# A change to a kernel

A Trainium2 kernel in raw Bass. Each change is traced through the code before it is run; then its result is given, and at the end why.

## The inputs

From the reference program:

~~~python
kernel_name = 'mk_conv_preact_d2_conv_nchw256_r2_41809a'
~~~

The reference program's inputs, by name, type and shape:

~~~text
x: float32 [16, 128, 32, 32]
L0_conv_g1: float32 [128]
L0_conv_w_qkv: float32 [384, 128]
L0_conv_mem_kv: float32 [2, 4, 32, 4]
L0_conv_w_out: float32 [128, 128]
L0_conv_b_out: float32 [128]
L0_conv_g2: float32 [128]
L1_conv_expert_weight: float32 [3, 128, 128, 3, 3]
L1_conv_rconv_w: float32 [16, 128]
L1_conv_rconv_b: float32 [16]
L1_conv_fc_w: float32 [384, 256]
L1_conv_fc_b: float32 [384]
~~~

## The kernel

This version passes the check below. Parts that the changes do not touch are left out, as marked.

~~~python
from contextlib import ExitStack
import concourse.bass as bass
from concourse import mybir
F32 = mybir.dt.float32
F32R = mybir.dt.float32r
ALU = mybir.AluOpType
ACT = mybir.ActivationFunctionType
AX = mybir.AxisListType
def attention_condconv_kernel(
    nc: bass.Bass,
    x: bass.AP,
    g1: bass.AP,
    w_qkv: bass.AP,
    mem_kv: bass.AP,
    w_out: bass.AP,
    b_out: bass.AP,
    g2: bass.AP,
    expert_weight: bass.AP,
    rconv_w: bass.AP,
    rconv_b: bass.AP,
    fc_w: bass.AP,
    fc_b: bass.AP,
    out: bass.AP,
):
    B, C, H, W = x.shape
    N = H * W
    NT = N // 128
    _, HEADS, DH, MEM = mem_kv.shape
    HID = HEADS * DH
    K, CO, _, KH, KW = expert_weight.shape
    TAPS = KH * KW
    RC = rconv_w.shape[0]
    SP = 4
    CELL = (H // SP) * (W // SP)
    RF = RC * SP * SP
    GC = C // 32
    HH = H // 2
    QKV = 3 * HID
    VEXT = HID + 2
    GN_EPS, NORM_MIN = 1e-5, 1e-12
    assert C == 128 and HID == 128 and CO == 128 and HH * W == 512 and RF <= 512 and B % 2 == 0
    x_d = x.rearrange("b c h w -> b c (h w)")
    out_d = out.rearrange("b c h w -> b c (h w)")
    ctx = ExitStack()
    with ctx:
        def sb(name, shape, dt=F32):
            return ctx.enter_context(nc.sbuf_tensor(name, shape, dt))
        def psum(name, shape):
            return ctx.enter_context(nc.psum_tensor(name, shape, F32))
        def sem(name):
            return ctx.enter_context(nc.semaphore(name))
        ident = sb("ident", [128, 128])
        ones = sb("ones", [128, 128])
        ones_r = sb("ones_r", [128, 128], F32R)
        group_avg = sb("group_avg", [128, 128])
        head_mask = sb("head_mask", [128, 128])
        minus_half = sb("minus_half", [128, NT])
        wqkv_raw = sb("wqkv_raw", [128, 3, C])
        wqkv_t = sb("wqkv_t", [128, QKV])
        wqkv_hi = sb("wqkv_hi", [128, QKV], F32R)
        wqkv_lo = sb("wqkv_lo", [128, QKV], F32R)
        wout_raw = sb("wout_raw", [128, HID])
        wout_t = sb("wout_t", [128, C])
# ... lines 64 to 72 left out
        expert_raw = sb("expert_raw", [128, K, C * TAPS])
# ... lines 74 to 80 left out
        nmean = [sb(f"nmean{p}", [128, 2]) for p in range(2)]
        dev = sb("dev", [128, 2])
        spread = sb("spread", [128, 2])
        gvar = sb("gvar", [128, 2])
        rstd = [sb(f"rstd{p}", [128, 2]) for p in range(2)]
        xa = [sb(f"xa{p}", [128, N]) for p in range(2)]
        stats1 = sb("stats1", [128, 2, 6])
        shift1 = [sb(f"shift1_{p}", [128, 1]) for p in range(2)]
        x1 = sb("x1", [128, N])
        x1_sq = sb("x1_sq", [128, N])
        x1_hi = sb("x1_hi", [128, N], F32R)
        x1_lo = sb("x1_lo", [128, N], F32R)
        ssq1_sum = sb("ssq1_sum", [128, NT])
        ssq1 = sb("ssq1", [128, NT])
        scale1 = sb("scale1", [128, NT])
        qkv = sb("qkv", [128, NT, QKV + 2])
        k_max_part = sb("k_max_part", [128, HID])
        k_max = sb("k_max", [128, 1])
        k_diag = sb("k_diag", [128, 128], F32R)
# ... lines 100 to 102 left out
        q_exp = sb("q_exp", [128, NT * HEADS, DH])
        q_sum = sb("q_sum", [128, NT * HEADS])
        q_rsum = sb("q_rsum", [128, NT * HEADS])
        k_rsum = sb("k_rsum", [128, 1])
        context = sb("context", [128, HID])
        context_t = sb("context_t", [128, HID])
        q_t = [sb(f"q_t{p}", [128, N]) for p in range(2)]
        mix = [sb(f"mix{p}", [128, C]) for p in range(2)]
        xb = [sb(f"xb{p}", [128, N]) for p in range(2)]
        y_sq = sb("y_sq", [128, N])
        ssq2_sum = sb("ssq2_sum", [128, NT])
        ssq2 = sb("ssq2", [128, NT])
        scale2 = sb("scale2", [128, NT])
        y_scaled = sb("y_scaled", [128, NT, C])
        x2 = [sb(f"x2_{p}", [128, N]) for p in range(2)]
        stats2 = sb("stats2", [128, 2, 6])
        pooled = sb("pooled", [128, SP * SP])
        pooled_c = sb("pooled_c", [128, SP * SP])
        pooled_n = sb("pooled_n", [128, SP * SP])
# ... lines 122 to 129 left out
        gate = sb("gate", [128, K])
        gate_n = sb("gate_n", [128, K])
        w_first = sb("w_first", [128, TAPS * CO])
        w_second = sb("w_second", [128, TAPS * CO])
        w_full = sb("w_full", [128, TAPS * CO])
        w_hi = [sb(f"w_hi{p}", [128, TAPS, CO], F32R) for p in range(2)]
        w_lo = [sb(f"w_lo{p}", [128, TAPS, CO], F32R) for p in range(2)]
        img_hi = [sb(f"img_hi{p}", [128, H, W], F32R) for p in range(2)]
        img_lo = [sb(f"img_lo{p}", [128, H, W], F32R) for p in range(2)]
        result = [sb(f"result{p}", [128, N]) for p in range(2)]
        ps_conv = [psum(f"ps_conv{h}", [128, 512]) for h in range(2)]
        ps_qkv = [psum(f"ps_qkv{h}", [128, 512]) for h in range(2)]
        ps_y = psum("ps_y", [128, 1024])
        ps_att = psum("ps_att", [128, 512])
        ps_stat = psum("ps_stat", [128, 512])
        consts_loaded = sem("consts_loaded")
        late_consts_loaded = sem("late_consts_loaded")
        experts_loaded = sem("experts_loaded")
        pool_zeros = sem("pool_zeros")
        pool_consts = sem("pool_consts")
        setup_pe = sem("setup_pe")
        setup_dve = sem("setup_dve")
        setup_act = sem("setup_act")
        expert_tiles = sem("expert_tiles")
        experts_ready = sem("experts_ready")
        xa_loaded = [sem(f"xa_loaded{p}") for p in range(2)]
        xb_loaded = [sem(f"xb_loaded{p}") for p in range(2)]
        stored = [sem(f"stored{p}") for p in range(2)]
        stats1_done = sem("stats1_done")
        meanvar1_done = sem("meanvar1_done")
        shift1_done = sem("shift1_done")
        gmean_ps = sem("gmean_ps")
        nmean_done = sem("nmean_done")
        dev_done = sem("dev_done")
        spread_done = sem("spread_done")
        gvar_ps = sem("gvar_ps")
        gvar_done = sem("gvar_done")
        rstd_done = sem("rstd_done")
# ... lines 168 to 170 left out
        ssq1_sum_done = sem("ssq1_sum_done")
# ... lines 172 to 204 left out
        ssq2_sum_done = sem("ssq2_sum_done")
# ... lines 206 to 230 left out
        img_hi_done = sem("img_hi_done")
        img_lo_done = sem("img_lo_done")
        conv_ps = sem("conv_ps")
        result_done = sem("result_done")
        def tile(t):
            return slice(128 * t, 128 * t + 128)
        def half(h):
            return slice(512 * h, 512 * h + 512)
        def image(flat):
            return flat.rearrange("p (h w) -> p h w", w=W)
        def within(b):
            return not isinstance(b, int) or b < B
        def past(b, n):
            return not isinstance(b, int) or b >= n
        def slot_count(b, p):
            return 8 * (b - p) + 16
        OLDEST = 4
        STEPS = B + OLDEST
        FIRST, LAST = OLDEST + 2, B - 2
        def run_steps(eng, step):
            for t in range(-1, FIRST):
                step(t, t % 2)
            with eng.Fori(FIRST, LAST - 1, 2) as i:
                step(i, FIRST % 2)
                step(i + 1, 1 - FIRST % 2)
            for t in range(LAST, STEPS):
                step(t, t % 2)
        GAP = 3
        def columns(j):
            if not isinstance(j, int):
                return slice(0, 2)
            return slice(0 if j < B else 1, 2 if j >= GAP else 1)
        def turn(part, t, p, age):
            j = t - age
            if not isinstance(j, int) or 0 <= j < B + GAP:
                part(j, (p - age) % 2)
        def do(part, t, p, age, *args):
            b = t - age
            if not isinstance(b, int) or 0 <= b < B:
                part(b, (p - age) % 2, *args)
        block = ctx.enter_context(nc.Block())
        @block.sync
        def _(sp):
            def load_xa(b, p):
                if past(b, 2):
                    sp.wait_ge(x1_done, b - 1)
                    sp.wait_ge(x1_hi_done, b - 1)
                sp.dma_start(xa[p][:, :], x_d[b]).then_inc(xa_loaded[p], 16)
            def load_xb(b, p):
                if past(b, 2):
                    sp.wait_ge(x2_done, b - 1)
                sp.dma_start(xb[p][:, :], x_d[b]).then_inc(xb_loaded[p], 16)
            def store(b, p):
                sp.wait_ge(result_done, 2 * (b + 1))
                sp.dma_start(out_d[b], result[p][:, :]).then_inc(stored[p], 16)
            def load_constants():
                sp.dma_start(wqkv_raw[:, :, :], w_qkv.rearrange("(s o) c -> o s c", s=3)).then_inc(consts_loaded, 16)
                sp.dma_start(g1_c[:, :], g1.rearrange("(c a) -> c a", a=1)).then_inc(consts_loaded, 16)
                sp.dma_start(mem_c[:, :, :], mem_kv.rearrange("s h d m -> (h d) s m")).then_inc(consts_loaded, 16)
                sp.dma_start(wout_raw[:, :], w_out).then_inc(consts_loaded, 16)
                sp.dma_start(bias_raw[:, :], b_out.rearrange("(a c) -> a c", a=1).to_broadcast((128, C))).then_inc(consts_loaded, 16)
                sp.dma_start(rconv_raw[:, :], rconv_w).then_inc(consts_loaded, 16)
            def load_late_constants():
                sp.dma_start(g2_c[:, :], g2.rearrange("(c a) -> c a", a=1)).then_inc(late_consts_loaded, 16)
                sp.dma_start(rconv_bias[:, :], rconv_b.rearrange("(a r) -> a r", a=1).to_broadcast((128, RC))).then_inc(late_consts_loaded, 16)
                sp.dma_start(fc[:, :, :], fc_w.rearrange("(k c) j -> c k j", k=K)).then_inc(late_consts_loaded, 16)
                sp.dma_start(fc_bias[:, :], fc_b.rearrange("(k c) -> c k", k=K), allow_slow_non_contiguous=True).then_inc(late_consts_loaded, 16)
                sp.dma_start(expert_raw[:, :, :], expert_weight.rearrange("k o c i j -> o k (c i j)")).then_inc(experts_loaded, 16)
            def step(t, p):
                if isinstance(t, int) and t == 0:
                    load_constants()
                if isinstance(t, int) and t == 1:
                    load_late_constants()
                do(load_xa, t, p, -1)
                do(load_xb, t, p, 2)
                do(store, t, p, 4)
            run_steps(sp, step)
            for p in range(2):
                sp.wait_ge(stored[p], 16 * (B // 2))
        CONSTS, LATE_CONSTS = 16 * 6, 16 * 4
        EXPERT_FILLS = K * -(-TAPS // 4)
        @block.gpsimd
        def _(pool):
            nc.gpsimd.memset(ident[:, :], 0.0)
            nc.gpsimd.memset(group_avg[:, :], 1.0 / GC)
            nc.gpsimd.memset(head_mask[:, :], float(DH) ** -0.5)
            nc.gpsimd.memset(memv_t[:, :], 1.0)
            nc.gpsimd.memset(qkv[:, :, QKV:QKV + 2], 1.0)
            nc.gpsimd.memset(ones[:, :], 1.0).then_inc(pool_zeros, 1)
            pool.wait_ge(pool_zeros, 1)
            nc.gpsimd.affine_select(out=ident[:, :], in_=ident[:, :], compare_op=ALU.not_equal, fill=1.0,
                                    base=0, pattern=[[-1, 128]], channel_multiplier=1)
            for mask, size in ((group_avg, GC), (head_mask, DH)):
                blocks = mask[:, :].rearrange("p (g j) -> p g j", j=size)
                nc.gpsimd.affine_select(out=blocks, in_=blocks, compare_op=ALU.is_ge, fill=0.0, base=0,
                                        pattern=[[-size, 128 // size], [0, size]], channel_multiplier=1)
            nc.gpsimd.memset(minus_half[:, :], -0.5).then_inc(pool_zeros, 1)
            pool.wait_ge(pool_zeros, 2)
            for mask, size in ((group_avg, GC), (head_mask, DH)):
                blocks = mask[:, :].rearrange("p (g j) -> p g j", j=size)
                last = nc.gpsimd.affine_select(out=blocks, in_=blocks, compare_op=ALU.is_ge, fill=0.0, base=size - 1,
                                               pattern=[[size, 128 // size], [0, size]], channel_multiplier=-1)
            last.then_inc(pool_consts, 1)
            def inverse_deviations(j, p):
                pool.wait_ge(gvar_done, j + 1)
                if past(j, 2) and within(j - 2):
                    pool.wait_ge(x1_hi_done, j - 1)
                    pool.wait_ge(x1_done, j - 1)
                if past(j, 2 + GAP):
                    pool.wait_ge(gate_n_done, j - 1 - GAP)
                c = columns(j)
                nc.gpsimd.tensor_tensor(rstd[p][:, c], gvar[:, c], minus_half[:, c], ALU.pow).then_inc(rstd_done, 1)
            def gn1_shift(b, p):
                pool.wait_ge(rstd_done, b + 1)
                nc.gpsimd.tensor_tensor(shift1[p][:, :], nmean[p][:, 0:1], rstd[p][:, 0:1], ALU.mult).then_inc(shift1_done, 1)
            def normalise1(b, p):
                pool.wait_ge(xa_loaded[p], slot_count(b, p))
                if past(b, 1):
                    pool.wait_ge(x1_lo_done, b)
                    pool.wait_ge(x_t_ps, 2 * b)
                pool.wait_ge(shift1_done, b + 1).then_inc(x1_started, 1)
                nc.gpsimd.tensor_scalar(x1[:, :], xa[p][:, :], rstd[p][:, 0:1], shift1[p][:, :], ALU.mult, ALU.add).then_inc(x1_done, 1)
            def low1(b, p):
                pool.wait_ge(x1_done, b + 1)
                pool.wait_ge(x1_hi_done, b + 1)
                if past(b, 1):
                    pool.wait_ge(qkv_ps, NT * b)
                nc.gpsimd.tensor_tensor(x1_lo[:, :], x1[:, :], x1_hi[:, :].bitcast(F32), ALU.subtract).then_inc(x1_lo_done, 1)
            def rms1(b, p):
                pool.wait_ge(ssq1_done, b + 1)
                if past(b, 1):
                    pool.wait_ge(qkv_done, NT * b)
                nc.gpsimd.tensor_tensor(scale1[:, :], ssq1[:, :], minus_half[:, :], ALU.pow).then_inc(scale1_done, 1)
            def q_normalise(b, p):
                pool.wait_ge(q_rsum_done, b + 1)
                nc.gpsimd.tensor_tensor(q_exp[:, :, :], q_exp[:, :, :],
                                        q_rsum[:, :].unsqueeze(2).to_broadcast((128, NT * HEADS, DH)),
                                        ALU.mult).then_inc(q_norm_done, 1)
            def rms2(b, p):
                pool.wait_ge(ssq2_done, b + 1)
                if past(b, 1):
                    pool.wait_ge(y_scaled_done, b)
                nc.gpsimd.tensor_tensor(scale2[:, :], ssq2[:, :], minus_half[:, :], ALU.pow).then_inc(scale2_done, 1)
            def pooled_normalise(b, p):
                if not past(b, 1):
                    pool.wait_ge(setup_dve, 1)
                pool.wait_ge(pooled_c_done, b + 1)
                pool.wait_ge(rstd_done, b + GAP + 1)
                nc.gpsimd.tensor_tensor(pooled_n[:, :], pooled_c[:, :], rstd[(p + GAP) % 2][:, 1:2].to_broadcast((128, SP * SP)), ALU.mult).then_inc(pooled_n_done, 1)
            def routing_products(b, p):
                pool.wait_ge(pooled_n_done, b + 1)
                if past(b, 1):
                    pool.wait_ge(route_y_ps, b)
                nc.gpsimd.tensor_tensor(route_prod[:, :, :],
                                        rconv_t[:, :].unsqueeze(2).to_broadcast((128, RC, SP * SP)),
                                        pooled_n[:, :].unsqueeze(1).to_broadcast((128, RC, SP * SP)),
                                        ALU.mult).then_inc(route_prod_done, 1)
            def filters_low(b, p):
                pool.wait_ge(w_full_done, b + 1)
                pool.wait_ge(w_hi_done, b + 1)
                if past(b, 2):
                    pool.wait_ge(conv_ps, 2 * (b - 1))
                nc.gpsimd.tensor_tensor(w_lo[p][:, :, :].rearrange("p t o -> p (t o)"), w_full[:, :],
                                        w_hi[p][:, :, :].bitcast(F32).rearrange("p t o -> p (t o)"),
                                        ALU.subtract).then_inc(w_lo_done, 1)
            def step(t, p):
                turn(inverse_deviations, t, p, 1)
                do(pooled_normalise, t, p, 4)
                do(routing_products, t, p, 4)
                do(gn1_shift, t, p, 1)
                do(rms1, t, p, 2)
                do(rms2, t, p, 3)
                do(normalise1, t, p, 1)
                do(filters_low, t, p, 4)
                do(q_normalise, t, p, 2)
                do(low1, t, p, 1)
            run_steps(pool, step)
        @block.scalar
        def _(act):
            act.wait_ge(pool_zeros, 1)
            nc.scalar.activation(ones_r[:, :], ones[:, :], ACT.Copy).then_inc(setup_act, 1)
            act.wait_ge(setup_dve, 1)
            nc.scalar.activation(wqkv_hi[:, :], wqkv_t[:, :], ACT.Copy).then_inc(setup_act, 1)
            def squares1(b, p, h):
                act.wait_ge(x_t_ps, 2 * b + h + 1)
                if past(b, 1):
                    act.wait_ge(ssq1_done, b)
                    act.wait_ge(ssq1_sum_done, 2 * b)
                for t in range(NT // 2 * h, NT // 2 * (h + 1)):
                    last = nc.scalar.activation(x1_sq[:, tile(t)], ps_qkv[h][:, tile(t % (NT // 2))], ACT.Square,
                                                accum_out=ssq1_sum[:, t:t + 1])
                last.then_inc(ssq1_sum_done, 1)
            def high1(b, p):
                act.wait_ge(shift1_done, b + 1)
                act.wait_ge(xa_loaded[p], slot_count(b, p))
                if past(b, 1):
                    act.wait_ge(qkv_ps, NT * b)
                    act.wait_ge(x1_lo_done, b)
                nc.scalar.activation(x1_hi[:, :], xa[p][:, :], ACT.Identity, bias=shift1[p][:, :], scale=rstd[p][:, 0:1]).then_inc(x1_hi_done, 1)
            def qkv_evacuate(b, p, t):
                if t == 0:
                    act.wait_ge(scale1_done, b + 1)
                    if past(b, 1):
                        act.wait_ge(k_sub_done, b)
                        act.wait_ge(q_sub_done, b)
                        act.wait_ge(context_ps, b)
                act.wait_ge(qkv_ps, NT * b + t + 1)
                nc.scalar.activation(qkv[:, t, 0:QKV], ps_qkv[t % 2][:, 0:QKV], ACT.Copy, scale=scale1[:, t:t + 1]).then_inc(qkv_done, 1)
            def memk_exponent(b, p):
                act.wait_ge(memk_sub_done, b + 1)
                nc.scalar.activation(memk_exp[:, :], memk_exp[:, :], ACT.Exp).then_inc(memk_exp_done, 1)
            def k_exponent(b, p):
                act.wait_ge(k_sub_done, b + 1)
                nc.scalar.activation(k_exp[:, :, :], k_exp[:, :, :], ACT.Exp).then_inc(k_exp_done, 1)
            def q_exponent(b, p):
                act.wait_ge(q_sub_done, b + 1)
                nc.scalar.activation(q_exp[:, :, :], q_exp[:, :, :], ACT.Exp).then_inc(q_exp_done, 1)
            def context_evacuate(b, p):
                act.wait_ge(context_t_ps, b + 1)
                if past(b, 1):
                    act.wait_ge(mix_ps, b)
                nc.scalar.activation(context_t[:, :], ps_att[:, 0:HID], ACT.Copy).then_inc(context_t_done, 1)
            def q_evacuate(b, p, h):
                if past(b, 2):
                    act.wait_ge(y_ps, b - 1)
                act.wait_ge(q_t_ps, 2 * b + h + 1)
                nc.scalar.activation(q_t[p][:, half(h)], ps_qkv[h][:, :], ACT.Copy).then_inc(q_t_done, 1)
            def squares2(b, p):
                act.wait_ge(y_ps, b + 1)
                if past(b, 1):
                    act.wait_ge(ssq2_done, b)
                    act.wait_ge(ssq2_sum_done, b)
                for t in range(NT):
                    last = nc.scalar.activation(y_sq[:, tile(t)], ps_y[:, tile(t)], ACT.Square, accum_out=ssq2_sum[:, t:t + 1])
                last.then_inc(ssq2_sum_done, 1)
            def image_high(b, p):
                act.wait_ge(nmean_done, b + GAP + 1)
                if past(b, 2):
                    act.wait_ge(conv_ps, 2 * (b - 1))
                nc.scalar.activation(img_hi[p][:, :, :], image(x2[p][:, :]), ACT.Identity, bias=nmean[(p + GAP) % 2][:, 1:2]).then_inc(img_hi_done, 1)
            def gate_exponent(b, p):
                act.wait_ge(route_zr_done, b + 1)
                nc.scalar.activation(route_e[:, :], route_zr[:, :], ACT.Exp, scale=-1.0).then_inc(route_e_done, 1)
            def filters_first(b, p):
                if not past(b, 1):
                    act.wait_ge(experts_ready, EXPERT_FILLS)
                act.wait_ge(gate_n_done, b + 1)
                if past(b, 1):
                    act.wait_ge(w_second_done, b)
                nc.scalar.activation(w_first[:, :], experts[:, 0, :], ACT.Copy, scale=gate_n[:, 0:1]).then_inc(w_first_done, 1)
            def filters_high(b, p):
                act.wait_ge(w_full_done, b + 1)
                if past(b, 2):
                    act.wait_ge(conv_ps, 2 * (b - 1))
                nc.scalar.activation(w_hi[p][:, :, :].rearrange("p t o -> p (t o)"), w_full[:, :], ACT.Copy).then_inc(w_hi_done, 1)
            def experts_evacuate():
                n = 0
                for k in range(K):
                    for first in range(0, TAPS, 4):
                        taps = min(4, TAPS - first)
                        act.wait_ge(expert_tiles, n + 1)
                        last = nc.scalar.activation(experts[:, k, first * CO:(first + taps) * CO],
                                                    ps_conv[n % 2][:, 0:taps * CO], ACT.Copy).then_inc(experts_ready, 1)
                        n += 1
            def step(t, p):
                do(squares2, t, p, 3)
                do(qkv_evacuate, t, p, 2, 0)
                do(qkv_evacuate, t, p, 2, 1)
                do(gate_exponent, t, p, 4)
                do(qkv_evacuate, t, p, 2, 2)
                do(qkv_evacuate, t, p, 2, 3)
                do(filters_first, t, p, 4)
                do(qkv_evacuate, t, p, 2, 4)
                do(qkv_evacuate, t, p, 2, 5)
                do(qkv_evacuate, t, p, 2, 6)
                do(qkv_evacuate, t, p, 2, 7)
                do(filters_high, t, p, 4)
                do(q_exponent, t, p, 2)
                do(memk_exponent, t, p, 2)
                do(k_exponent, t, p, 2)
                if isinstance(t, int) and t == 2:
                    experts_evacuate()
                do(high1, t, p, 1)
                do(q_evacuate, t, p, 2, 0)
                do(context_evacuate, t, p, 2)
                do(q_evacuate, t, p, 2, 1)
                do(image_high, t, p, 3)
                do(squares1, t, p, 1, 0)
                do(squares1, t, p, 1, 1)
            run_steps(act, step)
        @block.vector
        def _(dve):
# ... lines 523 to 539 left out
            def gn1_stats(b, p):
                dve.wait_ge(xa_loaded[p], slot_count(b, p))
                if past(b, 1):
                    dve.wait_ge(meanvar1_done, b)
                for h in range(2):
                    last = v.bn_stats(stats1[:, h, :], xa[p][:, half(h)])
                last.then_inc(stats1_done, 1)
            def gn1_aggregate(b, p):
                if past(b, 1):
                    dve.wait_ge(gmean_ps, b)
                    dve.wait_ge(spread_done, b)
                dve.wait_ge(stats1_done, b + 1).then_inc(stats1_read, 1)
                v.bn_aggr(meanvar[:, 0, :], stats1[:, :, :].rearrange("p h s -> p (h s)")).then_inc(meanvar1_done, 1)
# ... lines 553 to 561 left out
            def differences(j, p):
                dve.wait_ge(nmean_done, j + 1)
                c = columns(j)
                v.tensor_tensor(dev[:, c], meanvar[:, c, 0], nmean[p][:, c], ALU.add).then_inc(dev_done, 1)
            def spreads(j, p):
                dve.wait_ge(dev_done, j + 1)
                if past(j, 1):
                    dve.wait_ge(gvar_ps, j)
                c = columns(j)
                for i in range(c.start, c.stop):
                    last = v.scalar_tensor_tensor(spread[:, i:i + 1], dev[:, i:i + 1], dev[:, i:i + 1], meanvar[:, i, 1:2], ALU.mult, ALU.add)
                last.then_inc(spread_done, 1)
            def variances(j, p):
                dve.wait_ge(gvar_ps, j + 1)
                if past(j, 1):
                    dve.wait_ge(rstd_done, j)
                c = columns(j)
                v.tensor_scalar(gvar[:, c], ps_stat[:, c], GN_EPS, None, ALU.add).then_inc(gvar_done, 1)
            def rms1(b, p):
                dve.wait_ge(ssq1_sum_done, 2 * (b + 1))
                if past(b, 1):
                    dve.wait_ge(scale1_done, b)
                v.tensor_scalar(ssq1[:, :], ssq1_sum[:, :], 1.0 / C, NORM_MIN ** 2 / C, ALU.mult, ALU.max).then_inc(ssq1_done, 1)
            def k_partial_max(b, p):
                dve.wait_ge(qkv_done, NT * (b + 1))
                if past(b, 1):
                    dve.wait_ge(k_part_ps, b)
                v.tensor_reduce(k_max_part[:, :], qkv[:, :, HID:2 * HID].rearrange("p t c -> p c t"), AX.X, ALU.max).then_inc(k_part_done, 1)
            def k_maximum(b, p):
                dve.wait_ge(k_part_ps, b + 1)
                if past(b, 1):
                    dve.wait_ge(k_diag_done, b)
                v.tensor_reduce(k_max[:, :], ps_att[:, 0:128], AX.X, ALU.max).then_inc(k_max_done, 1)
            def k_diagonal(b, p):
                dve.wait_ge(k_max_done, b + 1)
                if past(b, 1):
                    dve.wait_ge(k_shift_ps, b)
                v.scalar_tensor_tensor(k_diag[:, :], ident[:, :], k_max[:, :], memk_diag[:, :], ALU.mult, ALU.max).then_inc(k_diag_done, 1)
            def k_subtract(b, p):
                dve.wait_ge(k_shift_ps, b + 1)
                if past(b, 1):
                    dve.wait_ge(context_ps, b)
                v.tensor_tensor(memk_exp[:, :], memk_t[:, :], ps_att[0:MEM, 0:HID], ALU.subtract).then_inc(memk_sub_done, 1)
                v.tensor_tensor(k_exp[:, :, :], qkv[:, :, HID:2 * HID],
                                ps_att[:, 0:HID].unsqueeze(1).to_broadcast((128, NT, HID)), ALU.subtract).then_inc(k_sub_done, 1)
            def q_maximum(b, p):
                q = qkv[:, :, 0:HID].rearrange("p t (h d) -> p t h d", h=HEADS)
                dve.wait_ge(qkv_done, NT * (b + 1))
                if past(b, 1):
                    dve.wait_ge(q_sub_done, b)
                v.tensor_reduce(q_max[:, :].rearrange("p (t h) -> p t h", h=HEADS), q, AX.X, ALU.max).then_inc(q_max_done, 1)
            def q_subtract(b, p):
                q = qkv[:, :, 0:HID].rearrange("p t (h d) -> p t h d", h=HEADS)
                dve.wait_ge(q_max_done, b + 1)
                if past(b, 1):
                    dve.wait_ge(q_t_ps, 2 * b)
                v.tensor_tensor(q_exp[:, :, :].rearrange("p (t h) d -> p t h d", h=HEADS), q,
                                q_max[:, :].rearrange("p (t h) -> p t h", h=HEADS).unsqueeze(3).to_broadcast((128, NT, HEADS, DH)),
                                ALU.subtract).then_inc(q_sub_done, 1)
            def q_sums(b, p):
                dve.wait_ge(q_exp_done, b + 1)
                if past(b, 1):
                    dve.wait_ge(q_rsum_done, b)
                v.tensor_reduce(q_sum[:, :], q_exp[:, :, :], AX.X, ALU.add).then_inc(q_sum_done, 1)
            def q_reciprocal(b, p):
                dve.wait_ge(q_sum_done, b + 1)
                if past(b, 1):
                    dve.wait_ge(q_norm_done, b)
                v.reciprocal(q_rsum[:, :], q_sum[:, :]).then_inc(q_rsum_done, 1)
            def context_sums(b, p):
                dve.wait_ge(context_ps, b + 1)
                if past(b, 1):
                    dve.wait_ge(context_done, b)
                v.reciprocal(k_rsum[:, :], ps_att[:, HID:HID + 1]).then_inc(k_rsum_done, 1)
            def context_scale(b, p):
                dve.wait_ge(k_rsum_done, b + 1)
                if past(b, 1):
                    dve.wait_ge(context_t_ps, b)
                v.scalar_tensor_tensor(context[:, :], ps_att[:, 0:HID], k_rsum[:, :], head_mask[:, :], ALU.mult, ALU.mult).then_inc(context_done, 1)
            def mix_evacuate(b, p):
                dve.wait_ge(mix_ps, b + 1)
                if past(b, 2):
                    dve.wait_ge(y_ps, b - 1)
                v.tensor_tensor(mix[p][:, :], ps_att[:, 0:C], bias_share[:, :], ALU.add).then_inc(mix_done, 1)
            def rms2_mean(b, p):
                dve.wait_ge(ssq2_sum_done, b + 1)
                if past(b, 1):
                    dve.wait_ge(scale2_done, b)
                v.tensor_scalar(ssq2[:, :], ssq2_sum[:, :], 1.0 / C, NORM_MIN ** 2 / C, ALU.mult, ALU.max).then_inc(ssq2_done, 1)
            def y_scale(b, p):
                dve.wait_ge(scale2_done, b + 1)
                if past(b, 1):
                    dve.wait_ge(y_t_ps, b)
                v.tensor_tensor(y_scaled[:, :, :], ps_y[:, :].rearrange("p (t c) -> p t c", c=C),
                                scale2[:, :].unsqueeze(2).to_broadcast((128, NT, C)), ALU.mult).then_inc(y_scaled_done, 1)
# ... lines 657 to 664 left out
            def gn2_stats(b, p):
                dve.wait_ge(x2_done, b + 1)
                if past(b, 1):
                    dve.wait_ge(meanvar2_done, b)
                for h in range(2):
                    last = v.bn_stats(stats2[:, h, :], x2[p][:, half(h)])
                last.then_inc(stats2_done, 1)
            def gn2_aggregate(b, p):
                if past(b, 1):
                    dve.wait_ge(gmean_ps, b + GAP)
                    dve.wait_ge(spread_done, b + GAP)
                dve.wait_ge(stats2_done, b + 1).then_inc(stats2_read, 1)
                v.bn_aggr(meanvar[:, 1, :], stats2[:, :, :].rearrange("p h s -> p (h s)")).then_inc(meanvar2_done, 1)
            def gn2_pool(b, p):
                dve.wait_ge(x2_done, b + 1)
                if past(b, 1):
                    dve.wait_ge(pooled_c_done, b)
                v.tensor_reduce(pooled[:, :].rearrange("p (i j) -> p i j", j=SP),
                                x2[p][:, :].rearrange("p (i a j b) -> p i j a b", i=SP, j=SP, b=W // SP), AX.XY, ALU.add).then_inc(pooled_done, 1)
            def gn2_centre(b, p):
                dve.wait_ge(nmean_done, b + GAP + 1)
                dve.wait_ge(pooled_done, b + 1)
                if past(b, 1):
                    dve.wait_ge(pooled_n_done, b)
                v.tensor_scalar(pooled_c[:, :], pooled[:, :], 1.0 / CELL, nmean[(p + GAP) % 2][:, 1:2], ALU.mult, ALU.add).then_inc(pooled_c_done, 1)
            def image_low(b, p):
                dve.wait_ge(nmean_done, b + GAP + 1)
                dve.wait_ge(img_hi_done, b + 1)
                if past(b, 2):
                    dve.wait_ge(conv_ps, 2 * (b - 1))
                v.scalar_tensor_tensor(img_lo[p][:, :, :], image(x2[p][:, :]), nmean[(p + GAP) % 2][:, 1:2],
                                       img_hi[p][:, :, :].bitcast(F32), ALU.add, ALU.subtract).then_inc(img_lo_done, 1)
            def route_bias(b, p):
                dve.wait_ge(route_y_ps, b + 1)
                if past(b, 1):
                    dve.wait_ge(route_sum_done, b)
                v.tensor_tensor(route_y[:, :].rearrange("p (r s) -> p r s", s=SP * SP),
                                ps_stat[:, 0:RF].rearrange("p (r s) -> p r s", s=SP * SP),
                                rconv_bias[:, :].unsqueeze(2).to_broadcast((128, RC, SP * SP)), ALU.add).then_inc(route_y_done, 1)
            def route_sums(b, p):
# ... lines 705 to 708 left out
                for k in range(K):
                    last = v.scalar_tensor_tensor(route_terms[:, k, :], route_y[:, :], 0.0, fc[:, k, :], ALU.max, ALU.mult,
                                                  accum_out=route_sum[:, k:k + 1])
                last.then_inc(route_sum_done, 1)
            def route_logits(b, p):
                dve.wait_ge(route_sum_done, b + 1)
                if past(b, 1):
                    dve.wait_ge(route_zr_done, b)
                v.tensor_tensor(route_z[:, :], route_sum[:, :], fc_bias[:, :], ALU.add).then_inc(route_z_done, 1)
            def route_relu(b, p):
                dve.wait_ge(route_z_done, b + 1)
                if past(b, 1):
                    dve.wait_ge(route_e_done, b)
                v.tensor_scalar(route_zr[:, :], route_z[:, :], 0.0, None, ALU.max).then_inc(route_zr_done, 1)
            def gate_sum(b, p):
                dve.wait_ge(route_e_done, b + 1)
                if past(b, 1):
                    dve.wait_ge(gate_done, b)
                v.tensor_scalar(route_d[:, :], route_e[:, :], 1.0, None, ALU.add).then_inc(route_d_done, 1)
            def gate_reciprocal(b, p):
                dve.wait_ge(route_d_done, b + 1)
                if past(b, 1):
                    dve.wait_ge(gate_n_done, b)
                v.reciprocal(gate[:, :], route_d[:, :]).then_inc(gate_done, 1)
            def gate_scale(b, p):
                dve.wait_ge(gate_done, b + 1)
                dve.wait_ge(rstd_done, b + GAP + 1)
                if past(b, 1):
                    dve.wait_ge(w_full_done, b)
                    dve.wait_ge(w_first_done, b)
                v.tensor_scalar(gate_n[:, :], gate[:, :], rstd[(p + GAP) % 2][:, 1:2], None, ALU.mult).then_inc(gate_n_done, 1)
            def filters_second(b, p):
                if not past(b, 1):
                    dve.wait_ge(experts_ready, EXPERT_FILLS)
                dve.wait_ge(gate_n_done, b + 1)
                dve.wait_ge(w_first_done, b + 1)
                if past(b, 1):
                    dve.wait_ge(w_full_done, b)
                v.scalar_tensor_tensor(w_second[:, :], experts[:, 1, :], gate_n[:, 1:2], w_first[:, :], ALU.mult, ALU.add).then_inc(w_second_done, 1)
            def filters_third(b, p):
                dve.wait_ge(w_second_done, b + 1)
                if past(b, 1):
                    dve.wait_ge(w_hi_done, b)
                    dve.wait_ge(w_lo_done, b)
                v.scalar_tensor_tensor(w_full[:, :], experts[:, 2, :], gate_n[:, 2:3], w_second[:, :], ALU.mult, ALU.add).then_inc(w_full_done, 1)
            def residual2(b, p, h):
                dve.wait_ge(conv_ps, 2 * b + h + 1)
                if past(b, 2):
                    dve.wait_ge(stored[p], slot_count(b - 2, p))
                v.tensor_tensor(result[p][:, half(h)], ps_conv[h][:, :], x2[p][:, half(h)], ALU.add).then_inc(result_done, 1)
            def step(t, p):
                turn(means, t, p, 0)
                turn(differences, t, p, 0)
                turn(spreads, t, p, 0)
                do(gn2_centre, t, p, 3)
                do(mix_evacuate, t, p, 2)
                turn(variances, t, p, 0)
                if isinstance(t, int) and t == 0:
                    constants()
                do(image_low, t, p, 3)
                do(rms1, t, p, 1)
                do(route_bias, t, p, 3)
                do(route_sums, t, p, 3)
                do(route_logits, t, p, 3)
                do(rms2_mean, t, p, 2)
                do(route_relu, t, p, 3)
                do(gn1_stats, t, p, -1)
                do(gate_sum, t, p, 3)
                do(gate_reciprocal, t, p, 3)
                do(gate_scale, t, p, 3)
                do(y_scale, t, p, 2)
                do(residual2, t, p, 4, 0)
                do(filters_second, t, p, 3)
                do(gn1_aggregate, t, p, -1)
                do(filters_third, t, p, 3)
                do(k_partial_max, t, p, 1)
                do(q_maximum, t, p, 1)
                do(k_maximum, t, p, 1)
                do(k_diagonal, t, p, 1)
                do(q_subtract, t, p, 1)
                do(k_subtract, t, p, 1)
                do(q_sums, t, p, 1)
                do(residual2, t, p, 4, 1)
                do(q_reciprocal, t, p, 1)
                do(residual1, t, p, 2)
                do(gn2_stats, t, p, 2)
                do(context_sums, t, p, 1)
                do(gn2_aggregate, t, p, 2)
                do(context_scale, t, p, 1)
                do(gn2_pool, t, p, 2)
            run_steps(dve, step)
        @block.tensor
        def _(pe):
# ... lines 802 to 838 left out
            def group_variances(j, p):
                pe.wait_ge(spread_done, j + 1)
                c = columns(j)
                mm(ps_stat[:, c], group_avg[:, :], spread[:, c], start=True, stop=True).then_inc(gvar_ps, 1)
            def x_transpose(b, p, h):
                pe.wait_ge(x1_done, b + 1)
                if past(b, 1):
                    pe.wait_ge(q_t_done, 2 * b)
                for t in range(NT // 2):
                    last = tr(ps_qkv[h][:, tile(t)], x1[:, tile(NT // 2 * h + t)], ident[:, :])
                last.then_inc(x_t_ps, 1)
# ... lines 850 to 861 left out
            def k_part_transpose(b, p):
                pe.wait_ge(k_part_done, b + 1)
                if past(b, 1):
                    pe.wait_ge(mix_done, b)
                tr(ps_att[:, 0:128], k_max_part[:, :], ident[:, :]).then_inc(k_part_ps, 1)
            def k_shift(b, p):
                pe.wait_ge(k_diag_done, b + 1)
                mm(ps_att[:, 0:HID], ones_r[:, :], k_diag[:, :], start=True, stop=True).then_inc(k_shift_ps, 1)
            def contexts(b, p):
                pe.wait_ge(memk_exp_done, b + 1)
                pe.wait_ge(k_exp_done, b + 1)
                mm(ps_att[:, 0:VEXT], memk_exp[:, :], memv_t[:, :], start=True, stop=False)
                for t in range(NT):
                    last = mm(ps_att[:, 0:VEXT], k_exp[:, t, :], qkv[:, t, 2 * HID:3 * HID + 2], start=False, stop=(t == NT - 1))
                last.then_inc(context_ps, 1)
            def context_transpose(b, p):
                pe.wait_ge(context_done, b + 1)
                tr(ps_att[:, 0:HID], context[:, :], ident[:, :]).then_inc(context_t_ps, 1)
            def mixes(b, p):
                pe.wait_ge(context_t_done, b + 1)
                mm(ps_att[:, 0:C], context_t[:, :], wout_t[:, :], start=True, stop=True).then_inc(mix_ps, 1)
            def q_transpose(b, p, h):
                pe.wait_ge(q_norm_done, b + 1)
                pe.wait_ge(qkv_done, NT * (b + 1))
                for t in range(NT // 2):
                    tt = NT // 2 * h + t
                    last = tr(ps_qkv[h][:, tile(t)], q_exp[:, HEADS * tt:HEADS * (tt + 1), :].rearrange("p h d -> p (h d)"), ident[:, :])
                last.then_inc(q_t_ps, 1)
            def outputs(b, p):
                pe.wait_ge(mix_done, b + 1)
                pe.wait_ge(q_t_done, 2 * (b + 1))
                if past(b, 1):
                    pe.wait_ge(x2_done, b)
                for t in range(NT):
                    last = mm(ps_y[:, tile(t)], q_t[p][:, tile(t)], mix[p][:, :], start=True, stop=True)
                last.then_inc(y_ps, 1)
            def y_transpose(b, p):
                pe.wait_ge(y_scaled_done, b + 1)
                for t in range(NT):
                    last = tr(ps_y[:, tile(t)], y_scaled[:, t, :], ident[:, :])
                last.then_inc(y_t_ps, 1)
            def routing(b, p):
                pe.wait_ge(route_prod_done, b + 1)
                pe.wait_ge(gvar_done, b + GAP + 1)
                mm(ps_stat[:, 0:RF], ones[:, :], route_prod[:, :, :].rearrange("p r s -> p (r s)"),
                   start=True, stop=True).then_inc(route_y_ps, 1)
            TAP_ORDER = [TAPS // 2] + [tap for tap in range(TAPS) if tap != TAPS // 2]
            def convolution(b, p):
                pe.wait_ge(w_lo_done, b + 1)
                pe.wait_ge(img_lo_done, b + 1)
                pe.wait_ge(img_hi_done, b + 1)
                for h in range(2):
                    if past(b, 1):
                        pe.wait_ge(result_done, 2 * (b - 1) + h + 1)
                    n = 0
                    for tap in TAP_ORDER:
                        down, right = tap // KW - 1, tap % KW - 1
                        top, bottom = max(HH * h, -down), min(HH * (h + 1), H - down)
                        left, end = max(0, -right), min(W, W - right)
                        into = image(ps_conv[h][:, :])[:, top - HH * h:bottom - HH * h, left:end]
                        for weight, pixels in ((w_hi[p], img_hi[p]), (w_hi[p], img_lo[p]), (w_lo[p], img_hi[p])):
                            last = mm(into, weight[:, tap, :].bitcast(F32), pixels[:, top + down:bottom + down, left + right:end + right].bitcast(F32),
                                      start=(n == 0), stop=(n == 3 * TAPS - 1))
                            n += 1
                            if n == 3 * TAPS:
                                last.then_inc(conv_ps, 1)
                            yield
            def step(t, p):
                convolving = not isinstance(t, int) or t >= OLDEST
                products = convolution(t - OLDEST, (p - OLDEST) % 2) if convolving else iter(())
                def conv(n):
                    for _ in range(n):
                        next(products, None)
                conv(6)
                if isinstance(t, int) and t == 2:
                    expert_transposes()
                conv(4)
                do(contexts, t, p, 2)
                conv(2)
                do(q_transpose, t, p, 2, 0)
                do(q_transpose, t, p, 2, 1)
                do(context_transpose, t, p, 2)
                turn(group_means, t, p, 0)
                conv(2)
                do(mixes, t, p, 2)
                do(x_transpose, t, p, 1, 0)
                turn(group_variances, t, p, 0)
                if isinstance(t, int) and t == 0:
                    constants()
                do(x_transpose, t, p, 1, 1)
                do(outputs, t, p, 2)
                do(routing, t, p, 3)
                conv(4)
                do(project, t, p, 1, 0)
                do(project, t, p, 1, 1)
                conv(3)
                do(project, t, p, 1, 2)
                do(project, t, p, 1, 3)
                conv(6)
                do(project, t, p, 1, 4)
                do(project, t, p, 1, 5)
                conv(3)
                do(project, t, p, 1, 6)
                do(project, t, p, 1, 7)
                conv(14)
                do(k_part_transpose, t, p, 1)
                conv(2)
                do(y_transpose, t, p, 2)
                conv(1)
                do(k_shift, t, p, 1)
                conv(7)
            run_steps(pe, step)
_INS = ['x', 'L0_conv_g1', 'L0_conv_w_qkv', 'L0_conv_mem_kv', 'L0_conv_w_out', 'L0_conv_b_out', 'L0_conv_g2',
        'L1_conv_expert_weight', 'L1_conv_rconv_w', 'L1_conv_rconv_b', 'L1_conv_fc_w', 'L1_conv_fc_b']
def kernel(**inputs):
# ... lines 977 to 982 left out
    for name in _INS:
        a = _np.ascontiguousarray(inputs[name])
        arrays[f"in_{name}_dram"] = a
        args.append(nc.dram_tensor(f"in_{name}_dram", a.shape, _mybir.dt.from_np(a.dtype), kind="ExternalInput").ap())
    shape = inputs["x"].shape
    args.append(nc.dram_tensor("out_0_dram", shape, _mybir.dt.float32, kind="ExternalOutput").ap())
# ... lines 989 to 992 left out
~~~

## The check

Each version is built for the chip and then run in the instruction-level simulator with its race detector on. The run must end, and the outputs must be finite and agree with the reference within bounds. A version can fail by a data race, a semaphore race, a deadlock, NaN or inf, wrong values, a read of memory that it has not written, or a refusal by the build. The simulator fills memory that was never written with NaN and refuses most reads of bytes that still belong to an earlier tile.

## Change 1, to the kernel above

~~~diff
--- before.py
+++ after.py
@@ -136,6 +136,10 @@
         w_lo = [sb(f"w_lo{p}", [128, TAPS, CO], F32R) for p in range(2)]
         img_hi = [sb(f"img_hi{p}", [128, H, W], F32R) for p in range(2)]
         img_lo = [sb(f"img_lo{p}", [128, H, W], F32R) for p in range(2)]
+        left_hi = [sb(f"left_hi{p}", [128, H, W], F32R) for p in range(2)]
+        left_lo = [sb(f"left_lo{p}", [128, H, W], F32R) for p in range(2)]
+        right_hi = [sb(f"right_hi{p}", [128, H, W], F32R) for p in range(2)]
+        right_lo = [sb(f"right_lo{p}", [128, H, W], F32R) for p in range(2)]
         result = [sb(f"result{p}", [128, N]) for p in range(2)]
         ps_conv = [psum(f"ps_conv{h}", [128, 512]) for h in range(2)]
         ps_qkv = [psum(f"ps_qkv{h}", [128, 512]) for h in range(2)]
@@ -155,6 +159,8 @@
         xa_loaded = [sem(f"xa_loaded{p}") for p in range(2)]
         xb_loaded = [sem(f"xb_loaded{p}") for p in range(2)]
         stored = [sem(f"stored{p}") for p in range(2)]
+        shifted = [sem(f"shifted{p}") for p in range(2)]
+        edges_done = sem("edges_done")
         stats1_done = sem("stats1_done")
         meanvar1_done = sem("meanvar1_done")
         shift1_done = sem("shift1_done")
@@ -283,6 +289,15 @@
             def store(b, p):
                 sp.wait_ge(result_done, 2 * (b + 1))
                 sp.dma_start(out_d[b], result[p][:, :]).then_inc(stored[p], 16)
+            def flat(img):
+                return img[:, :, :].bitcast(F32).rearrange("p h w -> p (h w)")
+            def shift_images(b, p):
+                sp.wait_ge(img_hi_done, b + 1)
+                sp.dma_start(flat(left_hi[p])[:, 1:N], flat(img_hi[p])[:, 0:N - 1]).then_inc(shifted[p], 16)
+                sp.dma_start(flat(right_hi[p])[:, 0:N - 1], flat(img_hi[p])[:, 1:N]).then_inc(shifted[p], 16)
+                sp.wait_ge(img_lo_done, b + 1)
+                sp.dma_start(flat(left_lo[p])[:, 1:N], flat(img_lo[p])[:, 0:N - 1]).then_inc(shifted[p], 16)
+                sp.dma_start(flat(right_lo[p])[:, 0:N - 1], flat(img_lo[p])[:, 1:N]).then_inc(shifted[p], 16)
             def load_constants():
                 sp.dma_start(wqkv_raw[:, :, :], w_qkv.rearrange("(s o) c -> o s c", s=3)).then_inc(consts_loaded, 16)
                 sp.dma_start(g1_c[:, :], g1.rearrange("(c a) -> c a", a=1)).then_inc(consts_loaded, 16)
@@ -303,6 +318,7 @@
                     load_late_constants()
                 do(load_xa, t, p, -1)
                 do(load_xb, t, p, 2)
+                do(shift_images, t, p, 3)
                 do(store, t, p, 4)
             run_steps(sp, step)
             for p in range(2):
@@ -393,6 +409,11 @@
                 nc.gpsimd.tensor_tensor(w_lo[p][:, :, :].rearrange("p t o -> p (t o)"), w_full[:, :],
                                         w_hi[p][:, :, :].bitcast(F32).rearrange("p t o -> p (t o)"),
                                         ALU.subtract).then_inc(w_lo_done, 1)
+            def image_edges(b, p):
+                pool.wait_ge(shifted[p], 32 * (b - p) + 64)
+                for img, column in ((left_hi, 0), (left_lo, 0), (right_hi, W - 1), (right_lo, W - 1)):
+                    last = nc.gpsimd.memset(img[p][:, :, column:column + 1].bitcast(F32), 0.0)
+                last.then_inc(edges_done, 1)
             def step(t, p):
                 turn(inverse_deviations, t, p, 1)
                 do(pooled_normalise, t, p, 4)
@@ -401,6 +422,7 @@
                 do(rms1, t, p, 2)
                 do(rms2, t, p, 3)
                 do(normalise1, t, p, 1)
+                do(image_edges, t, p, 4)
                 do(filters_low, t, p, 4)
                 do(q_normalise, t, p, 2)
                 do(low1, t, p, 1)
@@ -910,17 +932,18 @@
                 pe.wait_ge(w_lo_done, b + 1)
                 pe.wait_ge(img_lo_done, b + 1)
                 pe.wait_ge(img_hi_done, b + 1)
+                pe.wait_ge(edges_done, b + 1)
                 for h in range(2):
                     if past(b, 1):
                         pe.wait_ge(result_done, 2 * (b - 1) + h + 1)
                     n = 0
                     for tap in TAP_ORDER:
-                        down, right = tap // KW - 1, tap % KW - 1
+                        down = tap // KW - 1
                         top, bottom = max(HH * h, -down), min(HH * (h + 1), H - down)
-                        left, end = max(0, -right), min(W, W - right)
-                        into = image(ps_conv[h][:, :])[:, top - HH * h:bottom - HH * h, left:end]
-                        for weight, pixels in ((w_hi[p], img_hi[p]), (w_hi[p], img_lo[p]), (w_lo[p], img_hi[p])):
-                            last = mm(into, weight[:, tap, :].bitcast(F32), pixels[:, top + down:bottom + down, left + right:end + right].bitcast(F32),
+                        hi, lo = ((left_hi, left_lo), (img_hi, img_lo), (right_hi, right_lo))[tap % KW]
+                        into = ps_conv[h][:, W * (top - HH * h):W * (bottom - HH * h)]
+                        for weight, pixels in ((w_hi[p], hi[p]), (w_hi[p], lo[p]), (w_lo[p], hi[p])):
+                            last = mm(into, weight[:, tap, :], pixels[:, top + down:bottom + down, :],
                                       start=(n == 0), stop=(n == 3 * TAPS - 1))
                             n += 1
                             if n == 3 * TAPS:
~~~

### Trace

1. Diff, in order:
   - Eight new SBUF tensors `left_hi`, `left_lo`, `right_hi`, `right_lo`, two slots each, `[128, H, W]` F32R.
   - New semaphores `shifted[0..1]` and `edges_done`.
   - SP gains `flat` and `shift_images`, four SBUF-to-SBUF DMAs per image, each adding 16 to `shifted[p]`.
   - SP step: `do(shift_images, t, p, 3)` between `load_xb` and `store`.
   - Pool gains `image_edges`, four memsets of one column, then `edges_done` +1. It is called at age 4 before `filters_low`.
   - PE convolution waits on `edges_done`, uses full rows of a shifted image, writes a flat range of `ps_conv[h]`, and drops both `.bitcast(F32)` calls.

2. Counts on `shifted`. Each image adds 4 x 16 = 64 to its slot. The wait is `32 * (b - p) + 64`. For b=0, p=0 it is 64; b=1, p=1 gives 64; b=2, p=0 gives 128; b=7, p=1 gives 256. The number of images in the slot is (b-p)/2+1, times 64, so the values match. Can image b+2 fill the count for image b? Its first DMA waits for `img_hi_done` b+3. `image_high(b+2)` waits for `conv_ps` 2(b+1), convolution b waits for `edges_done` b+1, and that needs the full count for b. The four increments are therefore counted whole, and no early completion from b+2 can leak in.

3. Reuse of the shifted slots. The DMAs for b+2 overwrite what convolution b read. By the same chain, `img_hi_done` b+3 implies `conv_ps` 2(b+1), so the matmuls of b have finished. The DMAs of b read `img_hi[p]` and `img_lo[p]`. Their overwrite at b+2 comes after `conv_ps` 2(b+1), hence after the DMAs completed. Both directions are ordered.

4. Edges and values. `left[i] = img[i-1]` for i=1..1023, and `right[i] = img[i+1]` for i=0..1022. Elements left[0] and right[1023] are not covered by DMA. `image_edges` zeroes column 0 of left and column W-1 of right in all rows, which covers both and removes values wrapped from neighbouring rows. The memsets follow the full DMA count, so the two writers do not overlap in time. Tap 0 has tap % 3 = 0 and takes left, which supplies pixel x-1; tap 2 takes right, x+1. Vertically, with h=0 and down=-1, top=max(0,1)=1 and bottom=16. The output range is W..16W and the pixel rows are 0..15, 15 rows on each side. The centre tap comes first with start true and covers all 512 columns. The results would be right.

5. Queue order. At step t SP issues load_xa(t+1), load_xb(t-2), shift(t-3), store(t-4). Shift waits for ACT `image_high(t-3)` and DVE `image_low(t-3)`, both in step t. Do those need something behind shift on SP? DVE `image_low` sits early and needs `nmean_done` and `img_hi_done`. ACT reaches `image_high` after work whose loads are already issued. The DVE `residual2(t-4)` waits for `stored` of t-6, issued at SP step t-2. Pool `image_edges(t-4)` at step t waits for DMAs issued at SP step t-1. No cycle appears.

6. Operand legality. The memsets target SBUF from GpSimd, and the DMAs have the same dtype on both sides with dim 0 as partitions. Byte offset 4 is element-aligned. The matmul has at most 512 columns in one bank. The output is now flat and the moving operand has rows and columns, with equal element counts; the Trainium skill does not say how the builder compares them. The body of `mm` is not printed here and is left open.

7. Space. Each new tensor is 1024 x 4 = 4096 B per partition, eight of them 32768 B. That is large, so the total must be formed. The assert gives N = 1024; NT = 8, QKV = 384, TAPS = 9, and K is at least 3, since `experts[:, 2, :]` is read. Every F32 or F32R element is 4 B.
   - ident, ones, ones_r, group_avg, head_mask: 2560; minus_half 32; four wqkv: 6144; two wout: 1024. Running total 9760.
   - expert_raw 3 x 1152 x 4 = 13824: 23584.
   - xa 8192; x1, x1_sq, x1_hi, x1_lo 16384: 48160.
   - qkv 8 x 386 x 4 = 12352: 60512. k_max_part and k_diag 1024: 61536.
   - q_exp 4096, context and context_t 1024: 66656.
   - q_t 8192, mix 1024, xb 8192: 84064.
   - y_sq 4096, y_scaled 4096, x2 8192: 100448.
   - w_first, w_second, w_full 3 x 4608 = 13824: 114272.
   - w_hi and w_lo 4 x 4608 = 18432: 132704.
   - img_hi and img_lo 16384, result 8192: 157280.
   - small printed ones (statistics, scales, q sums, pooled): about 800: 158080.

8. Declarations that are left out, bounded by printed uses. `experts[:, k, ...]` spans K x TAPS x CO: 13824. `k_exp` spans NT x HID: 4096. `memk_exp`, `memk_t`, `memk_diag`, `memv_t`, `bias_raw`, `bias_share` are 128 or 130 wide: about 3080. `rconv_raw` holds C columns: 512. q_max is about 128. That makes 179720. The routing tensors depend on RC: `fc` and `route_terms` are K x RF each, `route_prod` and `route_y` RF each, 8 x RF x 4 B. With RC = 8, RF = 128, that is 4096, plus about 200 of small ones: roughly 184000 before the change. This fits.

9. After the change: 184000 + 32768 is about 216800 B. The Trainium skill's SBUF page gives trn2 224 KiB active per partition, with about 208 KiB usable after the 16 KiB DMA-descriptor scratch: 212992 B. The excess is about 3800 B. Does another RC rescue it? Even RC = 1 (RF = 16) takes off only about 3600 B, leaving roughly 213200, still above. RC of 16 or 32 makes it worse by 4096 or 12288. All tensors are entered in one `ExitStack` and none is released early, so none share bytes. The allocation of the last SBUF tensors, `right_lo` or `result`, does not fit.

10. Weighing. Synchronisation, counts, edges and slot reuse all close. The space excess is met at allocation, before any simulation, and on every schedule. Its margin is a few KiB and rests on the declarations left out, which printed uses bound closely, and on the 208 KiB limit. The mixed-rank matmul operands would also be a build matter. The forecast is that the build will refuse the kernel for lack of SBUF space.

Verdict before the run: the build refuses it (chance of passing: 14 in 100).

### Result

The version was refused by the build.

~~~text
AssertionError: ran out of SBUF while allocating tensor right_lo1 (dt.float32r[128, 32, 32]); need 4096B, have 3552B (base=225792, top=229344)
  line 1012, in kernel: attention_condconv_kernel(nc, *args)
  line 142, in attention_condconv_kernel: right_lo = [sb(f"right_lo{p}", [128, H, W], F32R) for p in range(2)]
  line 47, in sb: return ctx.enter_context(nc.sbuf_tensor(name, shape, dt))
~~~

## Trying a fix

Step 9 found it: `right_lo1` needs 4096 B and has 3552, and both `result` tensors still follow, so 8736 B must be freed. `expert_raw` is dead once `experts_ready` reaches `EXPERT_FILLS`, before `w_first` is written; its three slices can hold `w_first`, `w_second` and `w_full`.

~~~diff
--- before.py
+++ after.py
@@ -130,7 +130,7 @@
         gate = sb("gate", [128, K])
         gate_n = sb("gate_n", [128, K])
-        w_first = sb("w_first", [128, TAPS * CO])
-        w_second = sb("w_second", [128, TAPS * CO])
-        w_full = sb("w_full", [128, TAPS * CO])
+        w_first = expert_raw[:, 0, :]
+        w_second = expert_raw[:, 1, :]
+        w_full = expert_raw[:, 2, :]
         w_hi = [sb(f"w_hi{p}", [128, TAPS, CO], F32R) for p in range(2)]
         w_lo = [sb(f"w_lo{p}", [128, TAPS, CO], F32R) for p in range(2)]
~~~

The aliases free 3 x 4608 = 13824 B against the 8736 needed, leaving 5088. The first writes follow the full `experts_ready` count, and `w_first_done` and `w_second_done` order the rest. The risks are a left-out later read of `expert_raw`, likely absent, and a second build fault: the flat `into` beside three-dimensional `pixels`, or the F32R operands. The space sum is firm, so passing is more likely than not. Chance of passing: 77 in 100.

The patched version passed the check.

The run confirms that the tensors fit, that the checker finds no race on the shared bytes, and that the flat `into` and the F32R operands are accepted; the patched version was not run on a chip. The patch cures the shortage, adds no wait and gives up no part of the change. That `expert_raw` "is dead once `experts_ready` reaches `EXPERT_FILLS`" rests partly on the left-out `expert_transposes`; the passing run supports it.

## Why change 1 failed

The rule comes from the message and the code: every `sb` tensor stays in one `ExitStack`, so nothing is released for reuse, and the sum of all of them, added to where allocation starts, must not pass the top. Without the eight new tensors the end is 205312, with 24032 B free; that room protected the passing kernel. The build refuses the failing version, so no program exists.

The trace in hindsight. The forecast was right. Steps 7 to 9 decided it by forming the space total.

Step 9 is false in this number: "The excess is about 3800 B". By the message the excess is 544 B at `right_lo1` and 8192 B for the two `result` tensors after it, 8736 B in all. Step 7 had already counted both `result` tensors, so the difference lies in the estimated total and the assumed limit, not in them.

Step 8's "roughly 184000 before the change" rested on left-out declarations and a guessed RC. If the 16 KiB scratch lies below the base, which the message does not say, the figure is about 188900 and the 208 KiB limit agrees with the top to within 32 B.

Step 6 left mixed-rank matmul operands open, and step 10 called them "a build matter". The failing build stopped at allocation, before it reached them. The patched version keeps those operands and passed, so the build accepts them.

To carry over. When a change adds SBUF tensors to a kernel that never releases any, multiply out the new bytes per partition and add them to the whole total, including tensors declared after them.
